# A change to a kernel

A Trainium2 kernel in raw Bass. Each change is traced through the code before it is run; then its result is given, and at the end why.

## The inputs

From the reference program:

~~~python
kernel_name = 'mk_xattn_ffn_d1_seqx_r2_4f4bd9'
~~~

The reference program's inputs, by name, type and shape:

~~~text
x: float32 [8, 512, 2048]
ctx_4096: float32 [8, 512, 2048]
L0_ffn_A_w: float32 [512, 2048]
L0_ffn_B_w: float32 [2048, 512]
L0_ffn_Wq_w: float32 [16, 2048]
L0_ffn_keys: float32 [64, 16]
~~~

## The kernel

This version passes the check below. Parts that the changes do not touch are left out, as marked.

~~~python
from contextlib import ExitStack
import numpy as np
import concourse.bass as bass
from concourse import mybir
F32 = mybir.dt.float32
F32R = mybir.dt.float32r
ALU = mybir.AluOpType
ACT = mybir.ActivationFunctionType
B, L, D = 8, 512, 2048
P = 128
CH = 512
GPB = D // CH
GROUPS = B * GPB
LT = L // P
CT = CH // P
# ... lines 16 to 20 left out
TOKENS = B * L
TT = TOKENS // P
KD = D // P
# ... lines 24 to 28 left out
def transform_tables():
    H = L // 2
# ... lines 31 to 36 left out
    fwd = []
    for par in range(2):
        th = 2 * pi * np.outer(p + 0.5, cyc[par]) / L
# ... lines 40 to 42 left out
        fwd += [c, s]
    no_mean = fwd[0].copy()
    no_mean[:, 0] = 0.0
    fwd.append(no_mean)
    for par in range(2):
        near = 2 * pi * np.outer(p + 0.5, neg[par]) / (2 * L)
        far = 2 * pi * np.outer(255 - p + 0.5, neg[par]) / (2 * L)
        fwd += [(cos(near) - cos(far)) / 2, (cos(near) + cos(far)) / 2,
                (sin(near) + sin(far)) / 2, (sin(near) - sin(far)) / 2]
    t = np.arange(L) + 0.5
    ones = -np.stack([sin(2 * pi * np.outer(t, neg[par]) / (2 * L)).sum(0) for par in range(2)], 1)
    lags = []
    for par in range(2):
        even = 2.0 * cos(2 * pi * np.outer(cyc[par], np.arange(H + 1)) / L) / L
        if par == 0:
            even[0] = alt(np.arange(H + 1)) / L
        odd = -2.0 * sin(2 * pi * np.outer(cyc[par], np.arange(H)) / L) / L
# ... lines 60 to 64 left out
    for par in range(2):
        for fn in (cos, sin):
            for half in range(2):
# ... lines 68 to 70 left out
                m = fn(2 * pi * np.outer(p + P * half, f) / L)
# ... lines 72 to 75 left out
                elif half == 0:
# ... lines 77 to 80 left out
    for par in range(2):
        for fn in (cos, sin):
            for half in range(2):
                m = fn(2 * pi * np.outer(p + P * half, neg[par]) / (2 * L))
# ... lines 85 to 87 left out
    def both(fn, f, length):
        return [2.0 * fn(2 * pi * np.outer(f, n + 0.5) / length) / (2 * L) for n in (p, 255 - p)]
    cyc_cos, cyc_sin = ([both(fn, cyc[par], L) for par in range(2)] for fn in (cos, sin))
    neg_cos, neg_sin = ([both(fn, neg[par], 2 * L) for par in range(2)] for fn in (cos, sin))
    for half, n in enumerate((p, 255 - p)):
        cyc_cos[0][half][0] /= 2
        cyc_sin[0][half][0] = alt(n) / (2 * L)
# ... lines 95 to 100 left out
    return {
        "fwd": cat(fwd), "lags": cat(lags), "wts": cat(wts), "back": cat(back), "ones": cat([ones]),
        "ident": np.eye(P, dtype=np.float32),
    }
def build_program(nc, x, ctx, a_w, b_w, wq_w, keys, tables, out):
    with ExitStack() as st:
        place = [st]
        def sb(name, shape, dt=F32):
            return place[0].enter_context(nc.sbuf_tensor(name, shape, dt))
        def under(name, shape):
            with nc.sbuf_tensor(name, shape, F32) as buf:
                return buf
        def ps(name, shape):
            return place[0].enter_context(nc.psum_tensor(name, shape, F32))
# ... lines 115 to 120 stand in the diff
        place[0] = early
# ... lines 122 to 128 stand in the diff
        v_neg[1], v_cyc[1] = sb("v_neg1", [P, 6, CH]), sb("v_cyc1", [P, 6, CH])
        w_hi, w_lo = sb("w_hi", [P, LT, CH], F32R), sb("w_lo", [P, LT, CH], F32R)
        wts_hi, wts_lo = sb("wts_hi", [P, 16, P], F32R), sb("wts_lo", [P, 16, P], F32R)
        prod = sb("prod", [P, 2, 4, CH])
        r_f, back = sb("r_f", [P, 8, CH]), sb("back", [P, 12, P])
        att_sb = sb("att_sb", [P, 4, CH])
        ones, rstd, shift = sb("ones", [P, 2]), sb("rstd", [P, LT]), sb("shift", [P, LT])
        consts = sb("consts", [P, 1 + LT])
        top, exp_top = sb("top", [P, CT, 16]), sb("exp_top", [P, CT, TOPK])
        neg_max, exp_sum, inv_sum = sb("neg_max", [P, CT]), sb("exp_sum", [P, CT]), sb("inv_sum", [P, CT])
        evac_ps = [ps(f"evac{s}", [P, CH]) for s in range(2)]
        lag_ps = [ps(f"lag{s}", [P, L]) for s in range(2)]
        pair_ps = ps("pair", [P, 4, CH])
        early.close()
        place[0] = st
        rows = [sb(f"rows{n}", [P, D]) for n in range(2)]
        xin, cin = sb("xin", [P, D // 2]), sb("cin", [P, D // 2])
        a_in = under("a_in", [P, KD, NFFN])
        a_lo, a_hi = sb("a_lo", [P, KD, NFFN], F32R), sb("a_hi", [P, KD, NFFN], F32R)
        rows += [sb(f"rows{n}", [P, D]) for n in range(2, RING)]
        xn, xt, xt_full = sb("xn", [P, D]), sb("xt", [P, 2, KD, P], F32R), sb("xt_full", [P, 2, 4, P])
        wq, keys4, q_sb = sb("wq", [P, KD, 32]), sb("keys4", [P, EXPERTS]), sb("q_sb", [P, P])
        best, best_neg, best_exp = sb("best", [P, TOPE]), sb("best_neg", [P, 1]), sb("best_exp", [P, TOPE])
        gate_sum, gate_inv = sb("gate_sum", [P, 1]), sb("gate_inv", [P, 1])
        scores, rest = sb("scores", [P, EXPERTS]), sb("rest", [P, EXPERTS])
        score_exp, gate = sb("score_exp", [P, EXPERTS]), sb("gate", [P, EXPERTS])
        zg = sb("zg", [P, NFFN])
        zt_hi, zt_lo = sb("zt_hi", [P, KN, P], F32R), sb("zt_lo", [P, KN, P], F32R)
        b_in = under("b_in", [P, 4, KN, 512])
        b_lo, b_hi = sb("b_lo", [P, 4, KN, 512], F32R), sb("b_hi", [P, 4, KN, 512], F32R)
        tp_ps = [ps(f"tp{n}", [P, 4, P]) for n in range(2)]
        z_ps, sc_ps, zt_ps = ps("z", [P, NFFN]), ps("score_sums", [P, 512]), ps("zt", [P, KN, P])
        out_ps = [ps(f"out{n}", [P, 512]) for n in range(2)]
        start_loaded = [sem(f"start_loaded{n}") for n in range(GPB)]
# ... lines 163 to 175 stand in the diff
        topk_step, exp_done, inv_done, picked = sem("topk_step"), sem("exp_done"), sem("inv_done"), sem("picked")
        weighted, w_folded = sem("weighted"), sem("w_folded")
        even_copied, att_done, stored = sem("even_copied"), sem("att_done"), sem("stored")
        rows_loaded = [[sem(f"rows_loaded{n}_{h}") for h in range(2)] for n in range(RING)]
        small_loaded, xin_loaded, out_stored = sem("small_loaded"), sem("xin_loaded"), sem("out_stored")
        cin_loaded, c_added = sem("cin_loaded"), sem("c_added")
        part_loaded = [sem(f"part_loaded{n}") for n in range(PARTS)]
        part_hi, part_lo = sem("part_hi"), sem("part_lo")
        x2_added, stat2_step, root2_done, norm2_ready = (
            sem("x2_added"), sem("stat2_step"), sem("root2_done"), sem("norm2_ready"))
        xn_ready, tp_ready = sem("xn_ready"), sem("tp_ready")
        tp_hi, tp_lo, tp_full = sem("tp_hi"), sem("tp_lo"), sem("tp_full")
        q_ready, q_copied, sc_ready, sc_copied = sem("q_ready"), sem("q_copied"), sem("sc_ready"), sem("sc_copied")
        route_step, gate_exp, gate_step, gate_ready = (
            sem("route_step"), sem("gate_exp"), sem("gate_step"), sem("gate_ready"))
        z_ready, zg_ready, zt_ready, zt_hi_done, zt_lo_done = (
            sem("z_ready"), sem("zg_ready"), sem("zt_ready"), sem("zt_hi_done"), sem("zt_lo_done"))
        out_ready, out_taken = sem("out_ready"), sem("out_taken")
# ... lines 194 to 201 left out
        def quarter(r, off):
            return (3 + r + off) % GPB, (3 + r + off) // GPB
        def at_group(arr, k, r, off):
            q, later = quarter(r, off)
            return arr[bass.ds(k + later, 1), :, :, q * CH:(q + 1) * CH].rearrange("o p j c -> (o p) j c")
# ... lines 207 to 210 left out
        def is_step(i, n):
            return isinstance(i, int) and i == n
        def evac_cyc(i, n):
            return n if is_step(i, 0) else 12 * i - 4 + n
        def evac_neg(i, n):
            return 4 + n if is_step(i, 0) else 12 * i + n
# ... lines 217 to 236 left out
        NORM_OPS = 5
        NORM_STEPS = LT + 1
        def steps(body):
            for i in range(GROUPS + 1):
                k, r = (i - 3) // GPB, (i - 3) % GPB
                body(k, r, i < GROUPS, i >= 1, i + 1 < GROUPS, k + 2 < B)
# ... lines 243 to 246 left out
        HALVES = (slice(0, D // 2), slice(D // 2, D))
# ... lines 248 to 269 left out
        def _(sp):
            def load_x(k, r, off):
                sp.dma_start(xfs[(3 + r + off) % 2][:], at_group(x_t, k, r, off)).then_inc(x_loaded[(3 + r + off) % 2], 16)
            def load_v(k, r, off):
                sp.dma_start(vf[:], at_group(ctx_t, k, r, off)).then_inc(v_loaded, 16)
            def load_last(k, r, off):
                q, later = quarter(r, off)
                row = ctx[bass.ds(k + later, 1), LAST_ROW:LAST_ROW + 1, q * CH:(q + 1) * CH].rearrange("o p c -> (o p) c")
                sp.dma_start(v_last[:], row.broadcast_to((P, CH))).then_inc(last_loaded, 16)
            def load_stat(k, r, dst, signal):
                sp.dma_start(dst, x_t[bass.ds(k + 2, 1), :, :, r * CH:(r + 1) * CH]
                             .rearrange("o p j c -> (o p) j c")).then_inc(signal, 16)
            for q, buf in enumerate((e[:], pick[:], p_f[:], r_f[:, 4:8, :])):
                load_stat(-2, q, buf, start_loaded[q])
            load_v(-1, 1, 0)
            sp.dma_start(fwd[:].rearrange("p n m -> p (n m)"), tables["fwd"]).then_inc(fwd_loaded, 16)
# ... lines 286 to 291 left out
            load_stat(-1, 0, stat_in[:], stat_loaded)
            def body(k, r, a, b, f, s):
                i = 4 * k + 3 + r
                if i + 2 < GROUPS:
                    sp.wait_ge(pair_ready, pair_x(i, 1) + 1)
                    load_x(k, r, 2)
# ... lines 298 to 304 stand in the diff
                    load_stat(k, r, stat_in[:], stat_loaded)
                if (i - 2) // GPB + 2 < B:
                    sp.wait_ge(stat_used, LT * (i + 3))
                    load_stat((i - 2) // GPB, (i - 2) % GPB, stat_in[:], stat_loaded)
                if is_step(i, GROUPS - 1):
                    last_group(i)
                if is_step(i, GROUPS):
                    last_step(i)
                if b:
                    sp.wait_ge(att_done, i)
                    sp.dma_start(at_group(att_t, k, r, -1), att_sb[:]).then_inc(stored, 16)
            def load_part(n):
                sp.dma_start(part_of(n, a_in, b_in), a_w[n] if n < 4 else b_w[n - 4]).then_inc(part_loaded[n], 16)
# ... lines 318 to 332 left out
            def last_group(i):
                sp.wait_ge(stored, 16 * GPB)
                sp.wait_ge(pair_ready, pair_x(i - 1, 1) + 1)
                sp.wait_ge(stat_used, LT * (1 + GPB * (B - 1)))
                for h in range(2):
                    load_rows(0, 0, h)
                load_others(0, 0, 0)
                sp.wait_ge(v_ready, i + 1)
                for h in range(2):
                    load_rows(0, 1, h)
                sp.wait_ge(pair_ready, pair_x(i, 1) + 1)
                load_part(0)
                sp.wait_ge(evac_ready, evac_neg(i, 3) + 1)
                sp.wait_ge(dc_ready, i + 1)
                load_part(1)
                load_part(2)
                load_others(0, 0, 1)
                sp.wait_ge(prod_ready, prod_w(i, 3) + 1)
                sp.wait_ge(dc_put, i)
                load_part(3)
                load_others(0, 1, 0)
            def last_step(i):
                sp.wait_ge(evac_ready, evac_wt(i, 3) + 1)
# ... lines 356 to 391 left out
        def _(pe):
# ... lines 393 to 405 left out
            def queries(t, q):
# ... lines 407 to 409 left out
                elif q == 0:
# ... lines 411 to 418 left out
            def body(k, r, a, b, f, s):
                i = 4 * k + 3 + r
                def ctx_cyclic():
                    pe.wait_ge(v_ready, i + 1)
                    for n, fold in enumerate((0, 3, 2, 1)):
# ... lines 424 to 428 left out
                        nc.tensor.matmul(evac_ps[n % 2][:], fwd[:, n, :], vf[:, fold, :], start=True, stop=True).then_inc(evac_ready, 1)
                def x_spectrum(n):
# ... lines 431 to 434 left out
                    elif not is_step(i, 0):
# ... lines 436 to 439 left out
                    for part, (t, fold) in enumerate(((4, 0), (1, 3)) if n == 0 else ((2, 2), (3, 1))):
                        last = nc.tensor.matmul(pair_ps[:, 2 * n + part, :], fwd[:, t, :], xfs[i % 2][:, fold, :], start=True, stop=True)
                    last.then_inc(pair_ready, 1)
                def ctx_negacyclic():
                    for n in range(4):
                        if n < 3:
                            pe.wait_ge(evac_act, 6 * i + 3 + n)
                        else:
                            pe.wait_ge(evac_dve, 2 * i + 1)
                        t = 5 + 4 * (n // 2) + 2 * (n % 2)
                        first, second = (3, 1) if n % 2 == 0 else (0, 2)
                        nc.tensor.matmul(evac_ps[n % 2][:], fwd[:, t, :], vf[:, first, :], start=True, stop=False)
                        nc.tensor.matmul(evac_ps[n % 2][:], fwd[:, t + 1, :], vf[:, second, :], start=False, stop=True).then_inc(evac_ready, 1)
                def turn_weights():
# ... lines 454 to 456 left out
                    for l in range(LT):
                        if l == 0 and a:
                            pe.wait_ge(evac_act, 6 * i + 6)
                        elif l == 1 and a:
                            pe.wait_ge(prod_ready, prod_x(i, 1) + 1)
                        elif l == 1:
                            pe.wait_ge(att_done, i - 1)
                        elif l == 3 and a:
                            pe.wait_ge(evac_dve, 2 * i + 2)
                        for t in range(CT):
                            last = nc.tensor.transpose(turned(l)[:, t * P:(t + 1) * P], pick[:, t, l * P:(l + 1) * P], ident[:])
                        last.then_inc(evac_ready, 1)
                def corr(tiles):
# ... lines 470 to 472 left out
                    for t in tiles:
                        if t >= 2:
                            pe.wait_ge(corr_summed, corr_at(i, t - 2, 1))
                        elif not is_step(i, 0):
# ... lines 477 to 483 left out
                def weights_spectrum(n):
# ... lines 485 to 487 left out
                    elif a:
                        pe.wait_ge(prod_ready, prod_x(i, n) + 1)
                    elif n == 0:
# ... lines 491 to 496 left out
                    for part, first in sorted(enumerate((cos_in, sin_in)), key=lambda pf: pf[1]):
                        if n == 0:
                            pe.wait_ge(w_lo_done, LT * (i - 1) + first + 2)
# ... lines 500 to 524 left out
                if b:
# ... lines 526 to 538 left out
                    pe.wait_ge(dc_put, i)
# ... lines 540 to 602 left out
        def _(dve):
            held = [0]
            def hold(sem_, value):
                dve.wait_ge(sem_, value)
                nc.vector.memset(pace[:, held[0] % 32:held[0] % 32 + 1], 0.0)
                held[0] += 1
            def statistics(src, q, n, tiles=range(LT)):
                for j in tiles:
                    op = nc.vector.bn_stats(bn_x[:, j, q, :], src[:, j, :])
# ... lines 612 to 621 stand in the diff
                dve.wait_ge(consts_set, 2)
                dve.wait_ge(norm_step, NORM_STEPS)
                nc.vector.tensor_tensor(near, near, root, ALU.mult).then_inc(norm_ready, 1)
                dve.wait_ge(norm_ready, 1)
                nc.vector.tensor_tensor(near, near, root, ALU.mult).then_inc(norm_ready, 1)
                dve.wait_ge(norm_ready, 2)
                nc.vector.scalar_tensor_tensor(rstd[:], near, 1.5, root, ALU.add, ALU.mult).then_inc(norm_ready, 2)
                dve.wait_ge(norm_ready, 4)
                nc.vector.tensor_tensor(shift[:], mv[:, :, 0], rstd[:], ALU.mult).then_inc(norm_ready, 1)
            def first_fold():
                xf = xfs[0]
                for n in range(2):
                    dve.wait_ge(normed, 2 * n + 2)
                    nc.vector.tensor_tensor(half_fold[:, n, :], xf[:, 2 * n, :], xf[:, 2 * n + 1, :], ALU.add)
                    nc.vector.tensor_tensor(half_fold[:, 2 + n, :], xf[:, 2 * n, :], xf[:, 2 * n + 1, :], ALU.subtract).then_inc(x_half if n else x0_half, 1)
                dve.wait_ge(x0_half, 1)
                dve.wait_ge(x_half, 1)
                nc.vector.tensor_tensor(xf[:, 0:2, :], half_fold[:, 0:4:2, :], half_fold[:, 1:4:2, :], ALU.add)
                nc.vector.tensor_tensor(xf[:, 2:4, :], half_fold[:, 0:4:2, :], half_fold[:, 1:4:2, :], ALU.subtract).then_inc(x_ready, 1)
            def invert(m):
                dve.wait_ge(root_done, 3 * m + 3)
                nc.vector.reciprocal(norm_x[1][:, :, 1], norm_x[1][:, :, 1]).then_inc(norm_step, 1)
            nc.vector.memset(pace[:], 0.0)
            for q, buf in enumerate((e[:], pick[:], p_f[:], r_f[:, 4:8, :])):
                dve.wait_ge(start_loaded[q], 16)
                statistics(buf, q, 0 if q == GPB - 1 else None)
            hold(stat_used, LT)
            means(0)
# ... lines 650 to 652 left out
            mean2, root2, near2 = norm_x[0][:, 0, :], norm_x[1][:, 0, 0:1], norm_x[1][:, 0, 1:2]
            bn_x2 = bn_x[:, 0, :, :]
            def part_low(n):
                dve.wait_ge(part_hi, n + 1)
                nc.vector.tensor_tensor(part_of(n, a_lo, b_lo), part_of(n, a_in, b_in), part_of(n, a_hi, b_hi).bitcast(F32),
                                        ALU.subtract).then_inc(part_lo, 1)
            def tile_low(t, q):
                dve.wait_ge(tp_hi, tp_at(t, q) + 1)
                part = slice(4 * q, 4 * q + 4)
                nc.vector.tensor_tensor(xt[:, 1, part, :], tp_ps[q % 2][:], xt[:, 0, part, :].bitcast(F32),
                                        ALU.subtract).then_inc(tp_lo, 1)
# ... lines 664 to 667 left out
            def tile_mean(t):
                hold(stat2_step, 9 * t + 4)
                nc.vector.bn_aggr(mean2, bn_x2.rearrange("p g s -> p (g s)")).then_inc(stat2_step, 1)
                dve.wait_ge(stat2_step, 9 * t + 5)
                nc.vector.tensor_scalar(root2, mean2[:, 1:2], EPS, None, ALU.add).then_inc(stat2_step, 1)
            def tile_normalizer(t):
# ... lines 674 to 677 left out
                nc.vector.tensor_tensor(root2, root2, near2, ALU.mult).then_inc(stat2_step, 1)
                dve.wait_ge(stat2_step, 9 * t + 8)
                nc.vector.scalar_tensor_tensor(root2, root2, -0.5, near2, ALU.mult, ALU.mult).then_inc(stat2_step, 1)
                dve.wait_ge(stat2_step, 9 * t + 9)
                nc.vector.scalar_tensor_tensor(rstd2[:, col], root2, 1.5, near2, ALU.add, ALU.mult).then_inc(norm2_ready, 1)
                dve.wait_ge(norm2_ready, 2 * t + 1)
                nc.vector.scalar_tensor_tensor(shift2[:, col], mean2[:, 0:1], -1.0, rstd2[:, col],
                                               ALU.mult, ALU.mult).then_inc(norm2_ready, 1)
            def body(k, r, a, b, f, s):
                i = 4 * k + 3 + r
                cur, before = (r + 1) % 2, r % 2
                def products(idx, pair, vs, plus_one):
                    c_ps, s_ps = (pair_ps[:, 2 * pair + part, :].unsqueeze(1).broadcast_to((P, 2, CH)) for part in range(2))
# ... lines 691 to 693 left out
                    if plus_one:
                        nc.vector.scalar_tensor_tensor(slot[:, 0:2, :], c_ps, 1.0, vs[:, 0:2, :], ALU.add, ALU.mult)
                    else:
                        nc.vector.tensor_tensor(slot[:, 0:2, :], c_ps, vs[:, 0:2, :], ALU.mult)
                    nc.vector.tensor_tensor(slot[:, 2:4, :], s_ps, vs[:, 1:3, :], ALU.mult).then_inc(prod_ready, 1)
                def evac_sin(n):
                    dve.wait_ge(evac_ready, evac_neg(i, 2 * n + 1) + 1)
                    if n == 0:
                        if is_step(i, 0):
                            dve.wait_ge(tables_loaded, 16 * 5)
                        dve.wait_ge(last_loaded, 16 * (i + 1))
                    nc.vector.scalar_tensor_tensor(v_neg[cur][:, 3 * n + 1, :], v_last[:], ones[:, n:n + 1], evac_ps[1][:],
                                                   ALU.mult, ALU.add).then_inc(evac_dve, 1)
                def sums_of(tiles):
                    for second in (0, 1):
                        for t in tiles:
                            even, odd = lag_ps[t % 2][:, 0:L // 2], e[:, t, L // 2:L]
                            if not second:
                                dve.wait_ge(odd_copied, CT * i + t + 1)
                                op = nc.vector.tensor_tensor(e[:, t, 0:L // 2], even, odd, ALU.add)
                            else:
                                dve.wait_ge(corr_summed, corr_at(i, t, 0))
                                op = nc.vector.tensor_tensor(odd[:, 1:], even[:, 1:], odd[:, 1:], ALU.subtract)
                            op.then_inc(corr_summed, 1)
                def topk(t, stage):
                    if stage == 0:
                        hold(corr_summed, corr_at(i, t, 1))
                        op = nc.vector.max(top[:, t, 0:8], e[:, t, :])
                    elif stage == 1:
                        dve.wait_ge(topk_step, topk_at(i, t, 0))
                        op = nc.vector.tensor_scalar(neg_max[:, t:t + 1], top[:, t, 0:1], -1.0, None, ALU.mult)
                    elif stage == 2:
                        op = nc.vector.match_replace(pick[:, t, :], top[:, t, 0:8], e[:, t, :], NEG)
                    elif stage == 3:
                        hold(topk_step, topk_at(i, t, 2))
                        op = nc.vector.max(top[:, t, 8:16], pick[:, t, :])
                    elif stage == 4:
                        dve.wait_ge(topk_step, topk_at(i, t, 3))
                        op = nc.vector.memset(top[:, t, TOPK:16], NEG)
                    else:
                        if t == 0:
                            dve.wait_ge(evac_act, 6 * i + 6)
                        hold(topk_step, topk_at(i, t, 4))
                        op = nc.vector.match_replace(left_in(t), top[:, t, 8:16], pick[:, t, :], NEG)
                    op.then_inc(topk_step, 1)
                def choose(t):
# ... lines 740 to 742 left out
                    nc.vector.scalar_tensor_tensor(e[:, t, :], left_in(t), NEG, e[:, t, :],
                                                   ALU.is_equal, ALU.mult).then_inc(picked, 1)
                def topk_stages(pair, stages):
                    for stage in stages:
                        for t in pair:
                            topk(t, stage)
                def choose_last():
# ... lines 750 to 759 stand in the diff
                        dve.wait_ge(evac_act, 6 * i + 2 * n + 2)
# ... lines 761 to 774 stand in the diff
                                                wts_hi[:].rearrange("p n m -> p (n m)").bitcast(F32),
                                                ALU.subtract).then_inc(tables_split, 1)
                last_step = is_step(i, GROUPS)
                if b:
                    for l in range(LT):
                        dve.wait_ge(w_hi_done, LT * (i - 1) + l + 1)
                        nc.vector.tensor_tensor(w_lo[:, l, :], turned(l), w_hi[:, l, :].bitcast(F32),
# ... lines 782 to 792 stand in the diff
                    tile_mean(0)
                if b:
                    for n in range(4):
                        blk = W_BLOCKS[n]
                        dve.wait_ge(pair_ready, pair_w(i, n) + 1)
                        if n == 0:
                            dve.wait_ge(minus_done, 4 * i)
                            dve.wait_ge(evac_act, 6 * i)
                            dve.wait_ge(evac_dve, 2 * i)
                            dve.wait_ge(dc_ready, i)
                        vs = (v_cyc if blk < 2 else v_neg)[before][:, 3 * (blk % 2):3 * (blk % 2) + 3, :]
# ... lines 804 to 813 left out
                    tile_low(0, 3)
                    part_low(1)
                    part_low(2)
                if a:
                    topk_stages((0, 1), range(6))
                    for t in (0, 1):
# ... lines 820 to 828 stand in the diff
                    dve.wait_ge(even_copied, i)
                    dve.wait_ge(pair_ready, pair_out(i, 1) + 1)
                    nc.vector.tensor_tensor(att_sb[:, 0:2, :], att_sb[:, 2:4, :], pair_ps[:, 2:4, :], ALU.add)
                    nc.vector.tensor_tensor(att_sb[:, 2:4, :], att_sb[:, 2:4, :], pair_ps[:, 2:4, :], ALU.subtract).then_inc(att_done, 1)
                if a and not is_step(i, GROUPS - 1):
                    choose_last()
# ... lines 835 to 841 left out
            def tile_step(u, k, r, a, b, f):
                if a:
                    dve.wait_ge(sc_ready, u + 1)
                    nc.vector.tensor_copy(scores[:], sc_ps[:, P:P + EXPERTS]).then_inc(sc_copied, 1)
                    hold(sc_copied, u + 1)
                    nc.vector.max(best[:, 0:8], scores[:]).then_inc(route_step, 1)
                    dve.wait_ge(route_step, 5 * u + 1)
                    nc.vector.tensor_scalar(best_neg[:], best[:, 0:1], -1.0, None, ALU.mult).then_inc(route_step, 1)
                    nc.vector.match_replace(rest[:], best[:, 0:8], scores[:], NEG).then_inc(route_step, 1)
                    hold(route_step, 5 * u + 3)
                    nc.vector.max(best[:, 8:16], rest[:]).then_inc(route_step, 1)
                    hold(route_step, 5 * u + 4)
                    nc.vector.match_replace(rest[:], best[:, 8:16], rest[:], NEG).then_inc(route_step, 1)
                if b:
                    dve.wait_ge(zt_hi_done, u)
                    nc.vector.tensor_tensor(zt_lo[:], zt_ps[:], zt_hi[:].bitcast(F32), ALU.subtract).then_inc(zt_lo_done, 1)
                if a:
# ... lines 859 to 862 left out
                    nc.vector.tensor_scalar(gate[:], rest[:], NEG, gate_inv[:], ALU.is_equal, ALU.mult).then_inc(gate_step, 1)
                    dve.wait_ge(gate_step, 2 * u + 2)
                    nc.vector.tensor_tensor(gate[:], gate[:], score_exp[:], ALU.mult).then_inc(gate_ready, 1)
                if not b:
                    part_low(4)
                if a:
# ... lines 869 to 872 left out
                    nc.vector.tensor_tensor(zg[:].rearrange("p (e r) -> p e r", r=RANK),
                                            z_ps[:].rearrange("p (e r) -> p e r", r=RANK),
                                            gate[:].unsqueeze(2).broadcast_to((P, EXPERTS, RANK)), ALU.mult).then_inc(zg_ready, 1)
                def add_out(q):
                    if b:
                        cols = slice(q * 512, (q + 1) * 512)
                        dve.wait_ge(out_ready, out_at(u - 1, q) + 1)
                        nc.vector.scalar_tensor_tensor(rows[r][:, cols], out_ps[q % 2][:], SCALING, rows[r][:, cols],
                                                       ALU.mult, ALU.add).then_inc(out_taken, 1)
# ... lines 882 to 907 left out
        def _(act):
            def norm(k, r, off, tiles, src=None):
                for j in tiles:
                    t = slice(j, j + 1)
                    part = xfs[(3 + r + off) % 2][:, j, :]
                    nc.scalar.activation(part, part if src is None else src[:, j, :], ACT.Identity, bias=shift[:, t], scale=rstd[:, t]).then_inc(normed, 1)
            def norm_inputs(k, r, off):
# ... lines 915 to 920 stand in the diff
                nc.scalar.activation(y[:, :, 0], mv[:, :, 1], ACT.Identity, bias=consts[:, 0:1], scale=-0.5).then_inc(root_done, 1)
                nc.scalar.activation(mv[:, :, 0], mv[:, :, 0], ACT.Copy, scale=-1.0).then_inc(root_done, 1)
                act.wait_ge(root_done, 3 * m + 1)
                nc.scalar.activation(y[:, :, 1], y[:, :, 0], ACT.Sqrt, scale=-2.0).then_inc(root_done, 1)
            def part_high(n):
                act.wait_ge(part_loaded[n], 16)
                nc.scalar.activation(part_of(n, a_hi, b_hi), part_of(n, a_in, b_in), ACT.Copy).then_inc(part_hi, 1)
            def tile_high(t, q):
# ... lines 929 to 932 left out
                nc.scalar.activation(xt_full[:, q % 2, :, :], tp_ps[q % 2][:], ACT.Copy).then_inc(tp_full, 1)
                act.wait_ge(tp_full, n + 1)
                nc.scalar.activation(xt[:, 0, 4 * q:4 * q + 4, :], xt_full[:, q % 2, :, :], ACT.Copy).then_inc(tp_hi, 1)
            def tile_root(t):
                act.wait_ge(stat2_step, 9 * t + 6)
                nc.scalar.activation(norm_x[1][:, 0, 1:2], norm_x[1][:, 0, 0:1], ACT.Sqrt).then_inc(root2_done, 1)
            def norm_tile(t, slot):
                act.wait_ge(norm2_ready, 2 * t + 2)
                col = bass.ds(t, 1)
                nc.scalar.activation(xn[:], rows[slot][:], ACT.Identity, bias=shift2[:, col],
                                     scale=rstd2[:, col]).then_inc(xn_ready, 1)
# ... lines 944 to 946 left out
            act.wait_ge(norm_ready, NORM_OPS)
            norm(-1, 1, 0, range(LT), e)
            norm(-1, 1, 1, range(LT), pick)
            def body(k, r, a, b, f, s):
                i = 4 * k + 3 + r
                cur, before = (r + 1) % 2, r % 2
                def evac_from(bank, n, dst):
                    act.wait_ge(evac_ready, n + 1)
                    nc.scalar.activation(dst, evac_ps[bank][:], ACT.Copy).then_inc(evac_act, 1)
                def minus(dst, src, n):
                    act.wait_ge(evac_act, n)
                    nc.scalar.activation(dst, src, ACT.Copy, scale=-1.0).then_inc(minus_done, 1)
                def weigh(g, t):
                    act.wait_ge(inv_done, CT * g + t + 1)
                    act.wait_ge(picked, CT * g + t + 1)
                    nc.scalar.activation(e[:, t, :], e[:, t, :], ACT.Copy, scale=inv_sum[:, t:t + 1]).then_inc(weighted, 1)
                def odd_copies(tiles):
                    for t in tiles:
                        act.wait_ge(lag_ready, CT * i + t + 1)
                        nc.scalar.activation(e[:, t, L // 2:L], lag_ps[t % 2][:, L // 2:L], ACT.Copy).then_inc(odd_copied, 1)
                def big_exp(g, t):
                    act.wait_ge(topk_step, topk_at(g, t, 2))
                    nc.scalar.activation(e[:, t, :], e[:, t, :], ACT.Exp, bias=neg_max[:, t:t + 1]).then_inc(exp_done, 1)
                def top_exp(g, t):
                    act.wait_ge(topk_step, topk_at(g, t, 3))
                    nc.scalar.activation(exp_top[:, t, :], top[:, t, 0:TOPK], ACT.Exp, bias=neg_max[:, t:t + 1],
                                         accum_out=exp_sum[:, t:t + 1]).then_inc(exp_done, 1)
                if a:
                    if b and not is_step(i, 1):
                        act.wait_ge(prod_ready, prod_w(i - 1, 3) + 1)
                    for part in range(2):
                        evac_from(part, evac_cyc(i, part), v_cyc[cur][:, part, :])
# ... lines 979 to 983 left out
                if a:
                    for part in range(2):
                        evac_from(part, evac_cyc(i, 2 + part), v_cyc[cur][:, 3 + part, :])
                    for n in range(2):
                        minus(v_cyc[cur][:, 3 * n + 2, :], v_cyc[cur][:, 3 * n, :], 6 * i + 2 * n + 1)
                if b and a:
                    for t in (2, 3):
# ... lines 991 to 996 stand in the diff
                if is_step(i, 0):
                    act.wait_ge(tables_loaded, 16 * 5)
                    nc.scalar.activation(wts_hi[:].rearrange("p n m -> p (n m)"),
                                         r_f[:, 0:4, :].rearrange("p n c -> p (n c)"), ACT.Copy).then_inc(tables_split, 1)
                if b:
                    for l in range(LT):
                        act.wait_ge(evac_ready, evac_wt(i, l) + 1)
                        nc.scalar.activation(w_hi[:, l, :], turned(l), ACT.Copy).then_inc(w_hi_done, 1)
                if a:
                    odd_copies((0, 1))
                if s and r == 3:
                    root(k + 2)
# ... lines 1009 to 1014 stand in the diff
                    part_high(1)
                    tile_root(0)
                    act.wait_ge(lag_ready, CT * GROUPS)
                    part_high(2)
                    act.wait_ge(prod_ready, prod_w(i, 1) + 1)
# ... lines 1020 to 1022 left out
                if b:
                    act.wait_ge(add_done, prod_w(i, 2) + 1)
                    act.wait_ge(dc_ready, i)
                    nc.scalar.activation(r_f[0:1, 0, :], v_cyc[before][0:1, 0, :], ACT.Copy).then_inc(dc_put, 1)
                if a:
                    for t in (0, 1):
                        big_exp(i, t)
                    for t in (0, 1):
                        top_exp(i, t)
# ... lines 1032 to 1037 stand in the diff
                    for t in (2, 3):
                        top_exp(i, t)
                    for t in (2, 3):
                        weigh(i, t)
                if is_step(i, GROUPS):
                    act.wait_ge(prod_ready, prod_w(i, 3) + 1)
                    act.wait_ge(dc_put, i)
                    for q in range(3):
                        tile_high(0, q)
                if b:
# ... lines 1048 to 1050 left out
                    nc.scalar.activation(att_sb[:, 2:4, :], pair_ps[:, 0:2, :], ACT.Copy).then_inc(even_copied, 1)
# ... lines 1052 to 1054 left out
            def tile_step(u, k, r, a, b, f):
                if a:
# ... lines 1057 to 1059 left out
                    nc.scalar.activation(q_sb[:], sc_ps[:, 0:P], ACT.Copy).then_inc(q_copied, 1)
# ... lines 1061 to 1065 left out
                if b:
# ... lines 1067 to 1069 left out
                    nc.scalar.activation(zt_hi[:], zt_ps[:], ACT.Copy).then_inc(zt_hi_done, 1)
                if a:
# ... lines 1072 to 1074 left out
                    nc.scalar.activation(score_exp[:], scores[:], ACT.Exp, bias=best_neg[:]).then_inc(gate_exp, 1)
                    act.wait_ge(route_step, 5 * u + 4)
                    nc.scalar.activation(best_exp[:], best[:], ACT.Exp, bias=best_neg[:], accum_out=gate_sum[:]).then_inc(gate_exp, 1)
# ... lines 1078 to 1094 left out
        def _(pool):
            def begin_fold_x(g):
                xf = xfs[g % 2]
                pool.wait_ge(normed, LT * g + LT)
# ... lines 1099 to 1102 left out
                nc.gpsimd.tensor_tensor(half_fold[:, 0:2, :], xf[:, 0:4:2, :], xf[:, 1:4:2, :], ALU.add)
                nc.gpsimd.tensor_tensor(half_fold[:, 2:4, :], xf[:, 0:4:2, :], xf[:, 1:4:2, :], ALU.subtract).then_inc(x_half, 1)
            def end_fold_x(g):
                xf = xfs[g % 2]
                pool.wait_ge(x_half, g + 1)
                nc.gpsimd.tensor_tensor(xf[:, 0:2, :], half_fold[:, 0:4:2, :], half_fold[:, 1:4:2, :], ALU.add)
                nc.gpsimd.tensor_tensor(xf[:, 2:4, :], half_fold[:, 0:4:2, :], half_fold[:, 1:4:2, :], ALU.subtract).then_inc(x_ready, 1)
            def begin_fold_v(g):
                pool.wait_ge(v_loaded, 16 * g + 16)
                pool.wait_ge(x_ready, g + 1)
                nc.gpsimd.tensor_tensor(half_fold[:, 0:2, :], vf[:, 0:4:2, :], vf[:, 1:4:2, :], ALU.add)
            def end_fold_v(g):
                nc.gpsimd.tensor_tensor(half_fold[:, 2:4, :], vf[:, 0:4:2, :], vf[:, 1:4:2, :], ALU.subtract).then_inc(v_half, 1)
                pool.wait_ge(v_half, g + 1)
                nc.gpsimd.tensor_tensor(vf[:, 0:2, :], half_fold[:, 0:4:2, :], half_fold[:, 1:4:2, :], ALU.add)
                nc.gpsimd.tensor_tensor(vf[:, 2:4, :], half_fold[:, 0:4:2, :], half_fold[:, 1:4:2, :], ALU.subtract).then_inc(v_ready, 1)
            def add_products(idx, slot, dst):
                pool.wait_ge(prod_ready, idx + 1)
                nc.gpsimd.tensor_tensor(dst, prod[:, slot, 0:2, :], prod[:, slot, 2:4, :], ALU.add).then_inc(add_done, 1)
            def fold_w(g, t):
                pool.wait_ge(weighted, CT * g + t + 1)
                up, down = e[:, t, 1:L // 2], e[:, t, L // 2 + 1:L]
                nc.gpsimd.tensor_tensor(pick[:, t, 1:L // 2], up, down, ALU.add).then_inc(w_folded, 1)
                nc.gpsimd.tensor_tensor(pick[:, t, L // 2 + 1:L], up, down, ALU.subtract).then_inc(w_folded, 1)
                nc.gpsimd.tensor_copy(pick[:, t, 0:L:L // 2], e[:, t, L // 2::-(L // 2)]).then_inc(w_folded, 1)
            def normalizers(m):
                mv, y = norm_x
                near, root = y[:, :, 0], y[:, :, 1]
                ready = NORM_OPS * m
                pool.wait_ge(norm_step, NORM_STEPS * (m + 1))
                nc.gpsimd.tensor_tensor(near, near, root, ALU.mult).then_inc(norm_ready, 1)
                pool.wait_ge(norm_ready, ready + 1)
                nc.gpsimd.tensor_tensor(near, near, root, ALU.mult).then_inc(norm_ready, 1)
                pool.wait_ge(norm_ready, ready + 2)
                nc.gpsimd.tensor_tensor(near, near, consts[:, 1:1 + LT], ALU.add).then_inc(norm_ready, 1)
                pool.wait_ge(norm_ready, ready + 3)
                nc.gpsimd.tensor_tensor(rstd[:], near, root, ALU.mult).then_inc(norm_ready, 1)
                pool.wait_ge(norm_ready, ready + 4)
                nc.gpsimd.tensor_tensor(shift[:], mv[:, :, 0], rstd[:], ALU.mult).then_inc(norm_ready, 1)
            def add_half(t, k, j, h):
                slot = j % RING
                half = rows[slot][:, HALVES[h]]
                first, second, op = (half, cin[:], ALU.add if slot in (0, 3) else ALU.subtract)
# ... lines 1146 to 1152 left out
                nc.gpsimd.tensor_tensor(half, xin[:], half, ALU.add).then_inc(x2_added, 1)
            nc.gpsimd.memset(consts[:, 0:1], -0.5 * EPS).then_inc(consts_set, 1)
            nc.gpsimd.memset(consts[:, 1:1 + LT], 1.5).then_inc(consts_set, 1)
            pool.wait_ge(v_loaded, 16)
            first = prod[:, 1, :, :]
            nc.gpsimd.tensor_tensor(first[:, 0:2, :], vf[:, 0:4:2, :], vf[:, 1:4:2, :], ALU.add)
            nc.gpsimd.tensor_tensor(first[:, 2:4, :], vf[:, 0:4:2, :], vf[:, 1:4:2, :], ALU.subtract).then_inc(v_half, 1)
            pool.wait_ge(v_half, 1)
            nc.gpsimd.tensor_tensor(vf[:, 0:2, :], first[:, 0:4:2, :], first[:, 1:4:2, :], ALU.add)
            nc.gpsimd.tensor_tensor(vf[:, 2:4, :], first[:, 0:4:2, :], first[:, 1:4:2, :], ALU.subtract).then_inc(v_ready, 1)
            begin_fold_x(1)
            end_fold_x(1)
            def body(k, r, a, b, f, s):
# ... lines 1166 to 1173 left out
                        fold_w(i - 1, t)
                if is_step(i, GROUPS):
                    add_half(1, 0, 1, 0)
                if a:
                    if not is_step(i, 0):
# ... lines 1179 to 1184 stand in the diff
                    if b:
                        end_fold_x(i + 1)
                    begin_fold_v(i + 1)
                if b:
                    if not is_step(i, 1):
                        pool.wait_ge(pair_ready, pair_out(i - 1, 1) + 1)
                    for n in range(4):
                        blk = W_BLOCKS[n]
                        add_products(prod_w(i, n), n % 2, r_f[:, 2 * blk:2 * blk + 2, :])
                        if n == 1 and s and r == 3:
                            pool.wait_ge(normed, LT * (i + 2))
# ... lines 1196 to 1209 left out
def laid_out(name, a):
    if name in _INS[:2]:
        return a[:, ROWS, :]
    if name == "L0_ffn_A_w":
        return a.reshape(NFFN, 4, 4, P).transpose(1, 3, 2, 0).reshape(4, P, D)
    if name == "L0_ffn_B_w":
        return a.reshape(4, 512, KN, P).transpose(0, 3, 2, 1).reshape(4, P, D)
# ... lines 1217 to 1223 left out
def kernel(**inputs):
# ... lines 1225 to 1237 left out
    out = nc.dram_tensor("out_0_dram", (B, L, D), _mybir.dt.float32, kind="ExternalOutput").ap()
# ... lines 1239 to 1241 left out
~~~

## The check

Each version is built for the chip and then run in the instruction-level simulator with its race detector on. The run must end, and the outputs must be finite and agree with the reference within bounds. A version can fail by a data race, a semaphore race, a deadlock, NaN or inf, wrong values, a read of memory that it has not written, or a refusal by the build. The simulator fills memory that was never written with NaN and refuses most reads of bytes that still belong to an earlier tile.

## Change 1, to the kernel above

~~~diff
--- before.py
+++ after.py
@@ -115,6 +115,8 @@
         def sem(name):
             return st.enter_context(nc.semaphore(name))
         ident, pace = sb("ident", [P, P]), sb("pace", [P, 32])
+        sum_x, square_x = sb("sum_x", [P, LT, GPB]), sb("square_x", [P, LT, GPB])
+        total_x, near_mean = sb("total_x", [P, 4, LT]), sb("near_mean", [P, LT])
         bn_x, norm_x = sb("bn_x", [P, LT, GPB, 6]), [sb(f"norm_x{n}", [P, LT, 2]) for n in range(2)]
         rstd2, shift2 = sb("rstd2", [P, TT]), sb("shift2", [P, TT])
         early = ExitStack()
@@ -122,7 +124,7 @@
         xfs, v_cyc, v_neg = [None, None], [None, None], [None, None]
         xfs[0], half_fold, stat_in = sb("xf0", [P, 4, CH]), sb("half_fold", [P, 4, CH]), sb("stat_in", [P, LT, CH])
         xfs[1], vf = sb("xf1", [P, 4, CH]), sb("vf", [P, 4, CH])
-        fwd, v_last = sb("fwd", [P, 13, P]), sb("v_last", [P, CH])
+        fwd, v_last, dc_last = sb("fwd", [P, 13, P]), sb("v_last", [P, CH]), sb("dc_last", [1, CH])
         v_cyc[0], v_neg[0] = sb("v_cyc0", [P, 6, CH]), sb("v_neg0", [P, 6, CH])
         p_f, lags = sb("p_f", [P, 4, CH]), sb("lags", [P, 2, L])
         e, pick = sb("e", [P, CT, L]), sb("pick", [P, CT, L])
@@ -163,13 +165,14 @@
         tables_loaded, fwd_loaded, tables_split, x0_half = (
             sem("tables_loaded"), sem("fwd_loaded"), sem("tables_split"), sem("x0_half"))
         stat_loaded, stat_used = sem("stat_loaded"), sem("stat_used")
+        stat_summed, near_done, mean_step = sem("stat_summed"), sem("near_done"), sem("mean_step")
         norm_step, root_done, norm_ready = sem("norm_step"), sem("root_done"), sem("norm_ready")
         consts_set = sem("consts_set")
         x_loaded = [sem(f"x_loaded{n}") for n in range(2)]
         v_loaded, last_loaded, normed = sem("v_loaded"), sem("last_loaded"), sem("normed")
         x_half, x_ready, v_half, v_ready = sem("x_half"), sem("x_ready"), sem("v_half"), sem("v_ready")
         evac_ready, evac_act, evac_dve, minus_done = sem("evac_ready"), sem("evac_act"), sem("evac_dve"), sem("minus_done")
-        dc_ready, dc_put = sem("dc_ready"), sem("dc_put")
+        dc_scaled, dc_ready, dc_put = sem("dc_scaled"), sem("dc_ready"), sem("dc_put")
         w_hi_done, w_lo_done = sem("w_hi_done"), sem("w_lo_done")
         pair_ready, prod_ready, add_done = sem("pair_ready"), sem("prod_ready"), sem("add_done")
         lag_ready, odd_copied, corr_summed = sem("lag_ready"), sem("odd_copied"), sem("corr_summed")
@@ -298,7 +301,8 @@
                 if f:
                     sp.wait_ge(evac_ready, evac_neg(i, 3) + 1)
                     load_v(k, r, 1)
-                    sp.wait_ge(dc_ready, i + 1)
+                    sp.wait_ge(dc_scaled, i + 1)
+                    sp.wait_ge(evac_dve, 2 * i + 2)
                     load_last(k, r, 1)
                 if is_step(i, 0):
                     sp.wait_ge(stat_used, LT * 2)
@@ -612,10 +616,23 @@
                     if n is not None:
                         op.then_inc(stat_used, 1)
             def means(m):
-                if not is_step(m, 0):
-                    hold(norm_ready, NORM_OPS * m)
                 for j in range(LT):
                     nc.vector.bn_aggr(norm_x[0][:, j, :], bn_x[:, j, :, :].rearrange("p g s -> p (g s)")).then_inc(norm_step, 1)
+            def later_means(m):
+                mean, var = norm_x[0][:, :, 0], norm_x[0][:, :, 1]
+                sums, squares, off, off_square = (total_x[:, n, :] for n in range(4))
+                done = 4 * (m - 1)
+                dve.wait_ge(stat_used, LT * (GPB * m + 1))
+                nc.vector.tensor_reduce(sums, sum_x[:], mybir.AxisListType.X, ALU.add).then_inc(mean_step, 1)
+                nc.vector.tensor_reduce(squares, square_x[:], mybir.AxisListType.X, ALU.add).then_inc(mean_step, 1)
+                dve.wait_ge(mean_step, done + 2)
+                nc.vector.scalar_tensor_tensor(off, sums, 1.0 / D, near_mean[:], ALU.mult, ALU.add).then_inc(mean_step, 1)
+                dve.wait_ge(norm_ready, NORM_OPS * m)
+                nc.vector.tensor_scalar(mean, sums, 1.0 / D, None, ALU.mult).then_inc(norm_step, 1)
+                dve.wait_ge(mean_step, done + 3)
+                nc.vector.tensor_tensor(off_square, off, off, ALU.mult).then_inc(mean_step, 1)
+                dve.wait_ge(mean_step, done + 4)
+                nc.vector.scalar_tensor_tensor(var, squares, 1.0 / D, off_square, ALU.mult, ALU.subtract).then_inc(norm_step, LT - 1)
             def first_normalizers():
                 mv, y = norm_x
                 near, root = y[:, :, 0], y[:, :, 1]
@@ -750,10 +767,6 @@
                     topk_stages((2, 3), (4, 5))
                     for t in (2, 3):
                         choose(t)
-                def first_statistics():
-                    if not is_step(i, 0):
-                        dve.wait_ge(stat_loaded, 16 * (i + 2))
-                        statistics(stat_in, r, i, (0, 1))
                 if a:
                     for n in range(2):
                         dve.wait_ge(pair_ready, pair_x(i, n) + 1)
@@ -761,14 +774,8 @@
                         dve.wait_ge(minus_done, 4 * i + n + 1)
                         products(prod_x(i, n), n, v_cyc[cur][:, 3 * n:3 * n + 3, :], False)
                     evac_sin(0)
-                    if s:
-                        first_statistics()
                     evac_sin(1)
-                    nc.vector.scalar_tensor_tensor(v_cyc[cur][0:1, 0, :], v_last[0:1, :], float(L), v_cyc[cur][0:1, 0, :],
-                                                   ALU.mult, ALU.add).then_inc(dc_ready, 1)
                     if is_step(i, 0):
-                        dve.wait_ge(stat_loaded, 16)
-                        statistics(stat_in, 0, 0)
                         dve.wait_ge(tables_split, 1)
                         nc.vector.tensor_tensor(wts_lo[:].rearrange("p n m -> p (n m)"),
                                                 r_f[:, 0:4, :].rearrange("p n c -> p (n c)"),
@@ -782,11 +789,8 @@
                                                 ALU.subtract).then_inc(w_lo_done, 1)
                 if a:
                     sums_of((0, 1))
-                if s and not is_step(i, 0):
-                    statistics(stat_in, r, i, (2, 3))
-                    if r == 3:
-                        hold(stat_used, LT * (i + 3))
-                        means(k + 2)
+                if s and r == 3:
+                    later_means(k + 2)
                 if last_step:
                     half_statistics(0, 0, 0)
                     half_statistics(0, 0, 1)
@@ -820,9 +824,6 @@
                         choose(t)
                     sums_of((2, 3))
                     topk_stages((2, 3), range(4))
-                if is_step(i, 0):
-                    dve.wait_ge(stat_loaded, 32)
-                    statistics(stat_in, r, i)
                 if is_step(i, GROUPS - 1):
                     choose_last()
                 if b:
@@ -915,6 +916,22 @@
                 g = 4 * k + 3 + r + off
                 act.wait_ge(x_loaded[g % 2], 16 * (g // 2))
                 act.wait_ge(norm_ready, NORM_OPS * (k + quarter(r, off)[1]) + NORM_OPS)
+            def row_sums(g):
+                act.wait_ge(stat_loaded, 16 * (g + 1))
+                if g % GPB == 0 and g > 0:
+                    act.wait_ge(norm_step, NORM_STEPS * (g // GPB + 1))
+                for j in range(LT):
+                    nc.scalar.activation(stat_in[:, j, :], stat_in[:, j, :], ACT.Copy,
+                                         accum_out=sum_x[:, j, g % GPB:g % GPB + 1]).then_inc(stat_summed, 1)
+                if g % GPB == 0:
+                    act.wait_ge(stat_summed, LT * (g + 1))
+                    nc.scalar.activation(near_mean[:], sum_x[:, :, 0], ACT.Copy, scale=-1.0 / CH).then_inc(near_done, 1)
+            def row_squares(g):
+                act.wait_ge(stat_summed, LT * (g + 1))
+                act.wait_ge(near_done, g // GPB + 1)
+                for j in range(LT):
+                    nc.scalar.activation(stat_in[:, j, :], stat_in[:, j, :], ACT.Square, bias=near_mean[:, j:j + 1],
+                                         accum_out=square_x[:, j, g % GPB:g % GPB + 1]).then_inc(stat_used, 1)
             def root(m):
                 mv, y = norm_x
                 act.wait_ge(norm_step, NORM_STEPS * m + LT)
@@ -991,6 +1008,10 @@
                         weigh(i - 1, t)
                 if a:
                     evac_from(0, evac_neg(i, 0), v_neg[cur][:, 0, :])
+                    act.wait_ge(last_loaded, 16 * (i + 1))
+                    if not is_step(i, 0):
+                        act.wait_ge(dc_ready, i)
+                    nc.scalar.activation(dc_last[:], v_last[0:1, :], ACT.Copy, scale=float(L)).then_inc(dc_scaled, 1)
                     minus(v_neg[cur][:, 2, :], v_neg[cur][:, 0, :], 6 * i + 5)
                     evac_from(0, evac_neg(i, 2), v_neg[cur][:, 3, :])
                     minus(v_neg[cur][:, 5, :], v_neg[cur][:, 3, :], 6 * i + 6)
@@ -1009,6 +1030,9 @@
                 if i + 2 < GROUPS:
                     norm_inputs(k, r, 2)
                     norm(k, r, 2, range(LT))
+                if s:
+                    row_sums(0 if is_step(i, 0) else i + 1)
+                    row_squares(0 if is_step(i, 0) else i + 1)
                 if is_step(i, GROUPS):
                     act.wait_ge(prod_ready, prod_w(i - 1, 3) + 1)
                     part_high(0)
@@ -1032,6 +1056,9 @@
                     odd_copies((2, 3))
                     for t in (0, 1):
                         weigh(i, t)
+                if is_step(i, 0):
+                    row_sums(1)
+                    row_squares(1)
                 if is_step(i, GROUPS - 1):
                     for t in (2, 3):
                         big_exp(i, t)
@@ -1179,6 +1206,9 @@
                         pool.wait_ge(lag_ready, CT * i)
                     for n in range(2):
                         add_products(prod_x(i, n), n, p_f[:, 2 * n:2 * n + 2, :])
+                    pool.wait_ge(dc_scaled, i + 1)
+                    dc = v_cyc[(r + 1) % 2][0:1, 0, :]
+                    nc.gpsimd.tensor_tensor(dc, dc, dc_last[:], ALU.add).then_inc(dc_ready, 1)
                 if is_step(i, GROUPS - 1):
                     add_half(0, 0, 0, 0)
                 if f:
~~~

### Trace

1. Hunks in order.
 - Allocation: adds `sum_x`, `square_x`, `total_x` and `near_mean`, 208 B per partition in all, and `dc_last` [1, CH], 2 KiB, after `v_last`.
 - Semaphores: adds `stat_summed`, `near_done`, `mean_step` and `dc_scaled`.
 - SP: `load_last` waits `dc_scaled` i+1 and `evac_dve` 2i+2 instead of `dc_ready`.
 - DVE: `later_means` replaces `means` for m ≥ 1. The `statistics(stat_in, ...)` calls and the DC update are removed.
 - ACT: adds `row_sums` and `row_squares` after `norm`, a second pair at step 0, and the scaling into `dc_last`.
 - Pool: adds `dc_last` into `v_cyc[...][0:1, 0, :]` and increments `dc_ready`.

2. Space. Base in bytes: 512+128+64+64+64+16+384+64+128+128 = 1552. Early large buffers in KiB: 8×5 (xf0, half_fold, stat_in, xf1, vf), 6.5 fwd, 2, 2, 12, 12, 8, 4, 8, 8, 12, 12, 8, 8, 8, 8, 16, 16, 6, 8. That is 204.5 KiB = 209408 B. The small tail is about 620 B, taking `TOPK` ≤ 16. The total is about 211580 B against about 208 KiB. The early buffers fit by about 1,200 B, apart from padding that is not printed.

3. Numbering of the statistics groups. `load_stat(-1, 0, ...)` loads batch 1, quarter 0: g = 0. At step 0 (k=-1, r=1) the `is_step` load is g = 1 after `stat_used` 8, and the general load (i-2 = -2, batch 1, quarter 2) is g = 2 after 12. Step 1 loads g = 3 after 16; step 2 loads g = 4 after 20. Four increments come from the start (`statistics(buf, q, 0 ...)` for q = 3), and each group adds four. These SP thresholds match the new ACT increments.

4. ACT trips. Step 0 runs `row_sums(0)`, `row_squares(0)` and later `row_sums(1)`, `row_squares(1)`: `stat_used` reaches 12. Step 1 runs g = 2: 16. Step 2 is to run g = i+1 = 3: 20. Within a group, `row_squares` waits `stat_summed` LT*(g+1) before rereading `stat_in`, and `near_done` g//GPB+1 before using `near_mean`, so those same-engine dependencies carry waits.

5. Who needs g = 3? At step 2, k = -1 and r = 3, and `s` holds since 1 < 8. DVE runs `later_means(1)`, whose first instruction is `dve.wait_ge(stat_used, LT * (GPB * m + 1))` = 4*5 = 20. It can pass only after ACT's `row_squares(3)`. The question is whether ACT can get there.

6. ACT order at step 2. After `odd_copies((0, 1))` the printed lines are `if s and r == 3:` `root(k + 2)`. The next hunk region follows: `if i + 2 < GROUPS:` with `norm`, and only then the new `if s:` `row_sums(... i + 1)`. So `root(1)` is issued before `row_sums(3)`.

7. `root(1)` begins `act.wait_ge(norm_step, NORM_STEPS * m + LT)` = 5+4 = 9. `norm_step` holds 5 from batch 0: four `bn_aggr` increments in `means(0)` and one from `invert(0)`. The next four come from `later_means(1)`: one on the mean's `tensor_scalar` and `LT - 1` on the variance. Both stand behind the DVE wait for `stat_used` 20.

8. Could another source raise either count? `stat_used` is incremented only in `statistics` (the start gives 4; the removed calls gave the rest) and in `row_squares`. At this point it is 4+4+4+4 = 16. `norm_step` is otherwise raised only by `invert(m)`, which waits `root_done` 3m+3, produced by `root(m)` itself. So ACT waits for 9 with 5 present, and DVE waits for 20 with 16 present. The cycle is closed: ACT's `root(1)` → DVE's `later_means(1)` → ACT's `row_squares(3)`, which is queued behind `root(1)`. The Trainium skill's page on PSUM calls the ScalarE queue strict FIFO, so the later ACT instructions cannot overtake. In the old kernel DVE computed the statistics itself, so `root` needed nothing later from ACT.

9. Does something stop the run sooner, in steps 0 and 1? The DC path: Pool's add follows `add_products(prod_x(i, 1))`, so DVE's reads of `v_cyc[cur]` are done. DVE had waited `minus_done`, which covers ACT's read of that row. `dc_last` is rewritten only after `dc_ready` i, and `v_last` is reloaded only after both of its readers. Step 0's `row_sums(1)` waits `stat_loaded` 32; SP issues that load after `stat_used` 8, which `row_squares(0)` earlier on ACT supplies. Nothing stops there.

10. A late place: `last_group` (i = 31) still uses `dc_ready` i+1 before `load_part(2)`. The layout puts `a_in` at 24 to 56 KiB past the early base, so, taking `part_of` as consecutive quarters (its body is left out), part 2 covers 40 to 48 KiB and `v_last` sits at 46.5 to 48.5. `dc_ready` now comes from Pool and no longer implies that DVE's `evac_sin(1)` has read `v_last`; the `evac_ready` wait releases both sides alike. That would be a data race, but it lies 29 steps after the stall.

11. Weighing. The cycle of steps 5 to 8 is met at step 2 on every schedule, since it rests only on program order and counts. The overlap of step 10 is real on the printed lines but would never be reached. The forecast is that ACT and DVE wait on each other for ever in the third group.

Verdict before the run: it deadlocks (chance of passing: 3 in 100).

### Result

The version deadlocked.

~~~text
DeadlockException: Deadlock detected!
simulate(): machine quiescent with 51 timeline(s) still parked — deadlock:
  core 0 I-1080: parked on SemWait { wait: SyncWait { sync_type: semaphore, id: 136, ant_name: Some("prod_ready"), wait_mode: sem_ge_imm, wait_value: Some(11), wait_reg: None }, receive_overhead_ns: 29 }
  core 0 I-1098: parked on Devi
~~~

## Trying a fix

Steps 5 to 8 found it. The message, cut in its second entry, shows `prod_ready` 11: likely step 2's first weights product, queued on DVE behind `later_means(1)`. ACT's row work must precede `root`; `norm` needs `root`'s result. Step 10's overlap needs an `evac_dve` wait.

~~~diff
--- before.py
+++ after.py
@@ -349,4 +349,5 @@
                 sp.wait_ge(evac_ready, evac_neg(i, 3) + 1)
                 sp.wait_ge(dc_ready, i + 1)
+                sp.wait_ge(evac_dve, 2 * i + 2)
                 load_part(1)
                 load_part(2)
@@ -1026,4 +1027,7 @@
                 if a:
                     odd_copies((0, 1))
+                if s:
+                    row_sums(0 if is_step(i, 0) else i + 1)
+                    row_squares(0 if is_step(i, 0) else i + 1)
                 if s and r == 3:
                     root(k + 2)
@@ -1031,7 +1035,4 @@
                     norm_inputs(k, r, 2)
                     norm(k, r, 2, range(LT))
-                if s:
-                    row_sums(0 if is_step(i, 0) else i + 1)
-                    row_squares(0 if is_step(i, 0) else i + 1)
                 if is_step(i, GROUPS):
                     act.wait_ge(prod_ready, prod_w(i - 1, 3) + 1)
~~~

Group i+1 is loaded by SP in step i-1, so the moved calls need nothing from the current `root` or `norm`; `stat_used` reaches 20 before `root(1)` waits for 9. The added SP wait rests on `evac_sin(1)` alone. No count changes. The remaining risk is the 2 KiB shift from `dc_last`: late buffers now meet other early ones, partly under left-out waits. The printed overlaps look covered, so a pass is likelier than not. Chance of passing: 77 in 100.

The patched version passed the check.

The run confirms the three edits together, not the `evac_dve` wait alone; the patched version was not run on a chip. The patch cures the deadlock and keeps the change. It gives up the order in which ACT issues `norm` before the row work, also where `r` is not 3 and `root` is absent. "Group i+1 is loaded by SP in step i-1" fails for step 0, which uses group 0, loaded before the loop.

## Why change 1 failed

A wait must not stand ahead, in one engine's in-order queue, of work that its count needs, directly or through another engine. The rule comes from the code's waits plus the Trainium skill's PSUM page: the ScalarE queue is strict FIFO. Before the change, DVE ran both `statistics` and `means`, so no row work stood behind `root` on ACT. A chip (not run) would hang on the same unsatisfiable waits.

The trace in hindsight. The forecast was right. Steps 5 to 8 decided it, with 16 against 20 and 5 against 9 recounted correctly. Step 8's lists of incrementers pass over bodies left out, such as `half_statistics`, and the call of `invert(0)` in step 7 is not printed; the stop in step 2 fits both.

If the left-out numbering of the products makes `prod_ready` 11 belong to step 2, the message bears out step 9 that steps 0 and 1 do not stall. As printed, it shows neither the `norm_step` wait nor the `stat_used` wait; those come from the code. Step 10's second fault was not reached in the failing version, since the stall comes first. The printed waits support it, with the part layout guessed. The patched version lacks it: `sp.wait_ge(evac_dve, 2 * i + 2)` stands before `load_part(1)` and `load_part(2)`, so `evac_sin(1)` has finished reading `v_last`.

To carry over. When work moves from one engine to another, list what already stands ahead of it in the new engine's queue, and check that none of those waits needs, directly or through another engine, the result of moved work that still stands behind it.
